# Ternary, windowed and rotary attention, recurrent mixing, feed-forward and low-rank expert layers

A Trainium2 kernel in raw Bass, and a series of changes to it. Each change is traced through the code, then its result is given.

The kernel keeps the whole residual `X` in SBUF as 16 blocks of 128 rows by 256 columns and runs a setup stage, four attention or mixing stages over it in place, and a final expert stage that stores the output. Setup loads the first constants and seven weight matrices, rounds those matrices to ternary values and prepares the masks. Each stage opens a block with one instruction stream per engine, and `steps` turns a per-engine list of pieces and block shifts into a software pipeline. SP issues the transfers, the Tensor engine writes PSUM banks, the Vector and Scalar engines evacuate them, and the Vector, Scalar and Pool engines normalise and prepare operands. Counting semaphores order every hand-over, and `Chain` makes the Vector engine wait for its own earlier results.

## The inputs

The reference program's inputs, by name, type and shape:

~~~text
x: float32 [16, 128, 256]
ctx_2048: float32 [16, 128, 256]
L0_attn_w_q: float32 [256, 256]
L0_attn_w_k: float32 [256, 256]
L0_attn_w_v: float32 [256, 256]
L0_attn_w_o: float32 [256, 256]
L0_xattn_w: float32 [256]
L0_xattn_u: float32 [256]
L0_ffn_w1: float32 [704, 256]
L0_ffn_w2: float32 [704, 256]
L0_ffn_w3: float32 [256, 704]
L1_attn_Wq: float32 [256, 256]
L1_attn_Wk: float32 [64, 256]
L1_attn_Wv: float32 [64, 256]
L1_attn_Wo: float32 [256, 256]
L1_xattn_Wq: float32 [512, 256]
L1_xattn_Wk: float32 [256, 64]
L1_xattn_Wv: float32 [256, 64]
L1_xattn_Wsk: float32 [256, 64]
L1_xattn_Wsv: float32 [256, 64]
L1_xattn_Wo: float32 [256, 256]
L1_ffn_W_base: float32 [256, 256]
L1_ffn_b_base: float32 [256]
L1_ffn_A_s: float32 [256, 16]
L1_ffn_B_s: float32 [16, 256]
L1_ffn_A_r: float32 [6, 256, 16]
L1_ffn_B_r: float32 [6, 16, 256]
L1_ffn_W_router: float32 [256, 6]
L1_ffn_b_router: float32 [6]
~~~

## The kernel

This version passes the check below. Parts that the changes do not touch are left out, as marked.

~~~python
from contextlib import ExitStack
import numpy as np
import concourse.bass as bass
from concourse import mybir
F32 = mybir.dt.float32
F16 = mybir.dt.float16
BF16 = mybir.dt.bfloat16
ALU = mybir.AluOpType
ACT = mybir.ActivationFunctionType
AX = mybir.AxisListType
P = 128
NB = 16
C = 256
HID = 704
HPAD = 768
NE, RANK = 6, 16
MAGIC = 12582912.0
LN_EPS = 1e-5
BIG = -1e30
QSCALE8 = float(1.0 / np.sqrt(np.float32(8.0)))
def wait(eng, sem, value):
    if isinstance(value, int):
        if value <= 0:
            return
    else:
        assert value.min_val > 0
    eng.wait_ge(sem, value)
# ... lines 28 to 33 left out
    def link(self, ins):
        self.n += 1
        ins.then_inc(self.sem, 1)
        self.eng.wait_ge(self.sem, self.done + self.n)
# ... lines 38 to 61 left out
ORDERS = {
# ... lines 63 to 122 left out
def setup_stage(nc, net, dram):
    with ExitStack() as ctx:
        sums = ctx.enter_context(nc.sbuf_tensor("abs_sums", [P, 7], F32))
        mean = ctx.enter_context(nc.sbuf_tensor("abs_means", [P, 7], F32))
        inv = ctx.enter_context(nc.sbuf_tensor("inv_means", [P, 7], F32))
        wa = ctx.enter_context(nc.sbuf_tensor("w_attn_f32", [P, 2, 4 * C], F32))
        w12 = ctx.enter_context(nc.sbuf_tensor("w12_f32", [P, 2, 2, HPAD], F32))
        w3 = ctx.enter_context(nc.sbuf_tensor("w3_f32", [P, 6, C], F32))
        masks = ctx.enter_context(nc.sbuf_tensor("masks_f32", [P, 5, P], F32))
        ps = ctx.enter_context(nc.psum_tensor("ps_sum", [P, 512], F32))
        sems = []
        def sem(name):
            sems.append(ctx.enter_context(nc.semaphore(name)))
            return sems[-1]
        s_ones = sem("ones_loaded")
        s_const = sem("const_loaded")
        s_wa = sem("w_attn_loaded")
        s_wf = sem("w_ffn_loaded")
        s_zero = sem("pads_zeroed")
        s_sums = sem("sums_ready")
        s_tot = sem("totals_ready")
        s_ch = sem("setup_dve_chain")
        s_rnd = sem("magic_ready")
        s_tern = sem("ternary_ready")
        ctx.callback(clear_semaphores, nc, sems)
        block = ctx.enter_context(nc.Block())
        consts = [(net.ident[:], dram["ident"]), (net.ident16[:], dram["ident16"]), (masks[:], dram["masks"])]
        @block.sync
        def _(sp):
            sp.dma_start(wa[:], dram["w_l0"]).then_inc(s_wa, 16)
            sp.dma_start(net.ones[:], dram["ones"]).then_inc(s_ones, 16)
            net.load_x(sp, 0)
            sp.wait_ge(s_zero, 3)
            sp.dma_start(w12[:, :, 0, 0:HID], dram["w1"]).then_inc(s_wf, 16)
            sp.dma_start(w12[:, :, 1, 0:HID], dram["w2"]).then_inc(s_wf, 16)
            sp.dma_start(w3[:, 0:5, :], dram["w3"][0:640].rearrange("(t p) n -> p t n", p=P)).then_inc(s_wf, 16)
            sp.dma_start(w3[0:64, 5, :], dram["w3"][640:704]).then_inc(s_wf, 16)
            for dst, src in consts:
                sp.dma_start(dst, src).then_inc(s_const, 16)
            sp.wait_ge(s_const, 16 * len(consts))
        @block.gpsimd
        def _(pool):
            pool.memset(w12[:, :, 0, HID:HPAD], 0.0).then_inc(s_zero, 1)
            pool.memset(w12[:, :, 1, HID:HPAD], 0.0).then_inc(s_zero, 1)
            pool.memset(w3[:, 5, :], 0.0).then_inc(s_zero, 1)
            pool.memset(net.mhalf[:], -0.5).then_inc(net.s_ready, 1)
# ... lines 169 to 171 left out
        def _(dve):
            ch = Chain(dve, s_ch, 0)
            def ternary(first, last):
                ch.link(dve.reciprocal(inv[:, first:last], mean[:, first:last]))
                for m in range(first, last):
                    src = mats[m][0]
                    ch.link(dve.tensor_scalar(src, src, inv[:, m:m + 1], 1.0, ALU.mult, ALU.min))
                    dve.tensor_scalar(src, src, -1.0, MAGIC, ALU.max, ALU.add).then_inc(s_rnd, 1)
            def abs_sums(first, last):
                for m in range(first, last):
                    dve.tensor_reduce(sums[:, m:m + 1], mats[m][0], AX.XY, ALU.add, apply_absolute_value=True).then_inc(s_sums, 1)
            dve.wait_ge(s_wa, 16)
            abs_sums(0, 4)
            dve.wait_ge(s_tot, 1)
            ch.link(dve.tensor_scalar(mean[:, 0:4], ps[:, 0:4], 1.0 / (C * C), 1e-5, ALU.mult, ALU.max))
            dve.tensor_copy(net.gain_l0[:], mean[:, 0:4])
            ternary(0, 4)
            dve.wait_ge(s_zero, 3)
            dve.wait_ge(s_wf, 4 * 16)
            abs_sums(4, 7)
            dve.wait_ge(s_const, 16 * len(consts))
            dve.tensor_copy(net.identb[:], net.ident[:])
            for dst, heads, m in ((net.cmask[:, 0], 4, 0), (net.cmask[:, 1], 4, 1), (net.xmask[:, 1], 4, 4)):
                dve.tensor_copy(dst.rearrange("p (h k) -> p h k", k=P), masks[:, m].unsqueeze(1).to_broadcast([P, heads, P]))
            dve.tensor_copy(net.xmask[:, 2].rearrange("p (h k) -> p h k", k=64), masks[:, 4, 0:64].unsqueeze(1).to_broadcast([P, 8, 64]))
            for m in range(2):
                dve.tensor_copy(net.xmask[:, 0].rearrange("p (j t e k) -> p j t e k", j=2, t=2, e=2)[:, :, :, m, :],
                                masks[:, 2 + m].rearrange("p (t k) -> p t k", t=2).unsqueeze(1).to_broadcast([P, 2, 2, 64]))
            dve.wait_ge(s_tot, 2)
            ch.link(dve.tensor_scalar(mean[:, 4:7], ps[:, 4:7], 1.0 / (C * HID), 1e-8, ALU.mult, ALU.add))
            ternary(4, 7)
        @block.tensor
        def _(pe):
            pe.wait_ge(s_sums, 4)
            pe.wait_ge(s_ones, 16)
            pe.matmul(ps[:, 0:4], net.ones[:], sums[:, 0:4], start=True, stop=True).then_inc(s_tot, 1)
            pe.wait_ge(s_sums, 7)
            pe.wait_ge(s_rnd, 4)
            pe.matmul(ps[:, 4:7], net.ones[:], sums[:, 4:7], start=True, stop=True).then_inc(s_tot, 1)
        @block.scalar
        def _(act):
            for m, (src, dst) in enumerate(mats):
                act.wait_ge(s_rnd, m + 1)
                act.activation(dst, src, ACT.Copy, bias=-MAGIC).then_inc(s_tern, 1)
            act.wait_ge(s_tern, 7)
class Kind:
# ... lines 218 to 240 left out
def steps(stage, engine, it, par, n):
    for name, arg, shift in ORDERS[stage, engine]:
        b = it + shift
        if isinstance(it, int) and not 0 <= b < n:
            continue
        yield name, arg, b, (par + shift) % 2
def attention_stage(nc, net, dram, kd):
    with ExitStack() as ctx:
        def sb(name, shape, dt=F32):
            return ctx.enter_context(nc.sbuf_tensor(f"{kd.name}_{name}", shape, dt))
        sems = []
        def sem(name):
            sems.append(ctx.enter_context(nc.semaphore(f"{kd.name}_{name}")))
            return sems[-1]
        X, d, NC_, NST, NQB, NKB, NH, NJ = net.X, kd.d, kd.nc, kd.nst, kd.nqb, kd.nkb, kd.nh, kd.nj
        SLOTS = 2 * kd.per_pv
        banks = [ctx.enter_context(nc.psum_tensor(f"{kd.name}_bank{i}", [P, 512], F32)) for i in range(8)]
# ... lines 258 to 287 left out
        if kd.l1a:
            r1 = sb("rope_a", [P, 40, 8])
            r2 = sb("rope_b", [P, 40, 8])
            qkf = sb("qk_f32", [P, 320])
        if kd.l1x:
            ctx_in = sb("ctx_in", [P, 2, C])
            ct = sb("ctxT", [P, 2, P])
            pf = sb("projections", [P, 512])
        s_const = sem("const_ready")
        s_var = sem("var_ready")
        s_rstd = sem("rstd_ready")
        s_f1 = sem("f1_chain")
        s_f3 = sem("f3_chain")
        s_xn = sem("xn_ready")
        s_xq = sem("xq_ready")
# ... lines 303 to 337 left out
        G = kd.groups
        NLO = {"l0": 4, "l1a": 6, "l1x": 12}[kd.name]
        NMD = 2 * NJ
        XC = 2 if kd.l1x else 1
# ... lines 342 to 349 left out
        KX = NKB // 2
        def k_slot(j, t, src=0):
            v = ks[:, j * KX:(j + 1) * KX, 64 * j + 8 * t:64 * j + 8 * t + 8]
            return v.rearrange("p (s e) d -> p s e d", e=XC)[:, :, src, :]
# ... lines 354 to 361 left out
        def _(sp):
            if kd.l0:
                for q in range(1, 4):
                    net.load_x(sp, q)
                for dst, src in net.late_loads:
                    sp.dma_start(dst, src).then_inc(net.s_late, 16)
            if kd.l1x:
                sp.dma_start(ctx_in[:, 0, :], dram["ctx"][0]).then_inc(s_ctx[0], 16)
            def run(it, par):
                for piece, c, b, bp in steps(kd.name, "sp", it, par, NB):
                    if piece == "F7" and kd.l1x and not (isinstance(b, int) and b + 1 == NB):
                        wait(sp, s_xtp, b)
                        src = dram["ctx"][bass.ds(b + 1, 1)].rearrange("o p c -> (o p) c")
                        sp.dma_start(ctx_in[:, 1 - bp, :], src).then_inc(s_ctx[1 - bp], 16)
                    if piece == "F8a" and kd.l1x:
                        sp.wait_ge(s_pf, b + 1)
                        wait(sp, s_v, b - 1)
                        for t in range(2):
                            dst, src = slice(64 - 64 * t, 128 - 64 * t), slice(64 * t, 64 * t + 64)
                            col = 448 - 384 * t
                            sp.dma_start(vf[dst, bp, t].rearrange("p g d -> p (g d)"), pf[src, col:col + 64]).then_inc(s_vd, 16)
                    if piece == "M":
                        sp.wait_ge(s_mt, b + 1)
                        for part in range(2):
                            for j in range(NJ):
                                row = 64 * j + kd.mrow + part
                                r0 = part * NH + j * 16
                                sp.dma_start(qt[row:row + 1, bp, :, :], mt[r0:r0 + 16, :]).then_inc(s_md, 16)
            looped_iterations(sp, run, -2, 4, NB - 2, NB + 1)
            sp.wait_ge(s_md, 16 * NMD * NB)
            if kd.l1x:
                sp.wait_ge(s_vd, 32 * NB)
        @block.gpsimd
        def _(pool):
            pool.memset(qs[:], 0.0).then_inc(s_const, 1)
            pool.memset(ks[:], 0.0).then_inc(s_const, 1)
            pool.memset(vs[:], 0.0).then_inc(s_const, 1)
            pool.memset(mm[:], 0.0).then_inc(s_const, 1)
            pool.wait_ge(s_const, 4)
            if kd.l0:
                pool.memset(ks[:, :, 64:66], 1.0).then_inc(s_const, 1)
            else:
                for j in range(2):
                    pool.memset(ks[:, j * KX:(j + 1) * KX, 64 * j + 32:64 * j + 34], 1.0).then_inc(s_const, 1)
                if kd.l1x:
                    for j in range(2):
                        pool.tensor_copy(qs[:, :, 64 * j + 34:64 * j + 40], net.alibi_q[:, :, j, :]).then_inc(s_const, 1)
                        pool.tensor_copy(ks[:, j * KX:(j + 1) * KX, 64 * j + 34:64 * j + 40],
                                         net.alibi_k[:]).then_inc(s_const, 1)
            pool.memset(vs[:].rearrange("p b g (t e) -> p b (g t) e", e=32)[:, :, :, d:d + 1], 1.0).then_inc(s_const, 1)
            def run(it, par):
                for piece, c, b, bp in steps(kd.name, "pool", it, par, NB):
                    if piece == "F1":
                        pool.wait_ge(s_var, b + 1)
                        pool.tensor_tensor(rstd[:, bp, :], ve[:, bp, :], net.mhalf[:], ALU.pow).then_inc(s_rstd, 1)
                    elif piece == "V":
                        pool.wait_ge(s_rope if kd.l0 else s_lo, (1 if kd.l0 else NLO) * (b + 1))
                        wait(pool, s_pv, (b - 1) * kd.npv)
                        if kd.l1x:
                            pool.wait_ge(s_vd, 32 * (b + 1))
                        for t in range(tiles):
                            one = net.ones[:, 0:1].unsqueeze(2).to_broadcast([P, nvs, d])
                            ins = pool.tensor_tensor(vs[:, bp, :, 32 * t:32 * t + d], vf[:, bp, t], one, ALU.mult)
                        ins.then_inc(s_v, 1)
            looped_iterations(pool, run, -2, 4, NB - 2, NB + 1)
        @block.vector
        def _(dve):
            dve.wait_ge(s_const, n_const)
            def quant_scale(ch, src, s4):
                ch.link(dve.tensor_reduce(s4[:, 0:1], src, AX.X, ALU.max, apply_absolute_value=True))
                ch.link(dve.tensor_scalar(s4[:, 1:2], s4[:, 0:1], 1e-5, 1.0 / 127.0, ALU.max, ALU.mult))
                ch.link(dve.reciprocal(s4[:, 2:3], s4[:, 1:2]))
            def run(it, par):
                for piece, c, b, bp in steps(kd.name, "dve", it, par, NB):
                    xb = X[:, bass.ds(b * C, C)]
                    if piece == "F1":
                        if kd.l0 and isinstance(b, int) and b in (0, 4):
                            dve.wait_ge(net.s_x[b // 4], 16 if b == 0 else 3 * 16)
                        ch = Chain(dve, s_f1, b * 2)
                        ch.link_apart(dve.bn_stats(stats[:], xb), net)
                        ch.link(dve.bn_aggr(mv[:, bp, :], stats[:]))
                        dve.tensor_scalar(ve[:, bp, :], mv[:, bp, 1:2], LN_EPS, None, ALU.add).then_inc(s_var, 1)
                    elif piece == "F3":
                        dve.wait_ge(s_rstd, b + 1)
                        if kd.l0:
# ... lines 447 to 450 left out
                            ch.link(dve.tensor_scalar(tq[:], xn[:], amax[:, bp, 2:3], 127.0, ALU.mult, ALU.min))
                            dve.tensor_scalar(tq[:], tq[:], -128.0, MAGIC, ALU.max, ALU.add).then_inc(s_xn, 1)
                        else:
                            wait(dve, s_xtp, b)
                            dve.tensor_scalar(xn[:], xb, mv[:, bp, 0:1], rstd[:, bp, :], ALU.subtract,
                                              ALU.mult).then_inc(s_xn, 1)
                    elif piece == "F8a":
                        dve.wait_ge(s_pf if kd.l1x else s_proj, b + 1)
                        wait(dve, s_g, b * G)
                        wait(dve, s_v, b - 1)
# ... lines 461 to 468 left out
                        elif kd.l1a:
# ... lines 470 to 475 left out
                            dve.tensor_tensor(qkf[:].rearrange("p (h d) -> p h d", d=8), r1[:], r2[:],
                                              ALU.add).then_inc(s_f8, 1)
                            dve.tensor_copy(vf[:, bp, 0], pj[:, 320:384].rearrange("p (g d) -> p g d", d=8)).then_inc(s_lo, 1)
                        else:
# ... lines 480 to 510 left out
                                for j in range(2):
                                    a = (0 if src == 0 else 384) + 32 * j
                                    kf = pf[:, a:a + 32].rearrange("p (s d) -> p s d", d=8)
                                    for t in (1, 3):
                                        dve.tensor_tensor(k_slot(j, t, src), kf, k_slot(j, 0, src),
                                                          ALU.subtract).then_inc(s_lo, 1)
                    elif piece == "S":
                        dve.wait_ge(s_s, b * NC_ + c + 1)
                        ps = b_s[c % 2]
                        if kd.l0:
                            dst, src = nm[:, 4 * c:4 * c + 4], ps[:].rearrange("p (h k) -> p h k", k=P)
                        elif kd.l1a:
                            v = nm[:].rearrange("p (j x) -> p x j", j=2)
                            dst, src = v[:, 2 * c:2 * c + 2, :], ps[:].rearrange("p (x j k) -> p x j k", x=2, j=2)
                        else:
                            v = nm[:].rearrange("p (j x) -> p x j", j=2)
                            dst, src = v[:, c, :], ps[:].rearrange("p (j k) -> p j k", j=2)
                        dve.tensor_reduce(dst, src, AX.X, ALU.max, negate=True).then_inc(s_max, 1)
                    elif piece == "M":
                        ch = Chain(dve, s_mch, b * 1)
                        dve.wait_ge(s_max, (b + 1) * NC_)
                        wait(dve, s_mtp, b)
                        ch.link(dve.tensor_copy(mm[:, 0:NH], nm[:]))
                        dve.tensor_tensor(mm[:, NH:2 * NH], nm[:], mm[:, 0:NH], ALU.subtract).then_inc(s_mm, 1)
                    elif piece == "G" and c % 2 == 1:
                        dve.wait_ge(s_g, b * G + c + 1)
# ... lines 537 to 550 left out
                    elif piece == "T3" and kd.l0:
# ... lines 552 to 554 left out
                        ch.link(dve.tensor_scalar(o[:], o[:], omax[:, 2:3], 127.0, ALU.mult, ALU.min))
                        dve.tensor_scalar(o[:], o[:], -128.0, MAGIC, ALU.max, ALU.add).then_inc(s_t3r, 1)
                        ch.link(dve.tensor_scalar(so[:], net.gain_l0[:, 3:4], omax[:, 1:2], None, ALU.mult))
                    elif piece == "T5":
                        dve.wait_ge(s_y, b + 1)
                        if kd.l0:
                            dve.scalar_tensor_tensor(out=xb, in0=b_tail[:, 256:512], scalar=so[:], in1=xb,
                                                     op0=ALU.mult, op1=ALU.add).then_inc(s_x, 1)
                        else:
                            dve.tensor_tensor(xb, b_tail[:, 256:512], xb, ALU.add).then_inc(s_x, 1)
            looped_iterations(dve, run, -2, 4, NB - 2, NB + 1)
            dve.wait_ge(s_x, NB)
        @block.scalar
        def _(act):
            act.wait_ge(s_const, n_const)
            def run(it, par):
                for piece, c, b, bp in steps(kd.name, "act", it, par, NB):
# ... lines 572 to 585 left out
                    elif piece == "F8a":
                        wait(act, s_g, b * G)
                        pj = b_proj[0]
                        if kd.l0:
                            act.wait_ge(s_rope, b + 1)
                            for n in range(2):
                                src = pj[:, 256 * n:256 * n + 256].rearrange("p (h d) -> p h d", d=16)
                                src = src.unsqueeze(2).to_broadcast([P, 16, 2, 16])
                                dst = q_slots[:, :, 0:2, :] if n == 0 else k_slots[:, :, 0:4:2, :]
                                act.activation(dst, src, ACT.Copy, scale=sc[:, bp, n:n + 1]).then_inc(s_hi, 1)
                        else:
                            if kd.l1a:
# ... lines 598 to 624 left out
                    elif piece == "M":
                        act.wait_ge(s_mtp, b + 1)
                        wait(act, s_md, 16 * NMD * b)
                        act.copy(mt[:], b_s[0][0:2 * NH, 0:64].bitcast(F16)).then_inc(s_mt, 1)
                    elif piece == "ST":
                        act.wait_ge(s_st, b * NST + c + 1)
# ... lines 631 to 647 left out
        def _(pe):
            pe.wait_ge(s_const, n_const)
            def run(it, par):
                for piece, c, b, bp in steps(kd.name, "pe", it, par, NB):
# ... lines 652 to 701 left out
                    elif piece == "S":
                        if c == 0:
                            pe.wait_ge(s_ga, (b + 1) * ((G + 1) // 2))
                            pe.wait_ge(s_gd, (b + 1) * (G // 2))
                            wait(pe, s_mt, b)
                        wait(pe, s_max, b * NC_ + c - 1)
                        ps = b_s[c % 2]
                        if kd.l0:
# ... lines 710 to 714 left out
                        elif kd.l1a:
                            for x in range(2):
                                blk = 2 * c + x
                                s = blk // 4
                                rhs = kt[:, bp, :, :].rearrange("p (j s) k -> p j s k", j=2)[:, :, s, :]
                                ins = pe.matmul(ps[:, 256 * x:256 * x + 256], qt[:, bp, blk, :], rhs,
                                                start=True, stop=True)
                        else:
                            s = c // 4
                            rhs = kt[:, bp, :, :].rearrange("p (j s e) k -> p j s (e k)", j=2, s=4)[:, :, s, :]
                            pe.matmul(ps[:], net.identb[:], net.xmask[:, 0, :], start=True, stop=False)
                            ins = pe.matmul(ps[:], qt[:, bp, c, :], rhs, start=False, stop=True)
                        ins.then_inc(s_s, 1)
                    elif piece == "M":
                        pe.wait_ge(s_mm, b + 1)
                        pe.transpose(b_s[0][:, 0:64].bitcast(F16), mm[:], net.ident16[:]).then_inc(s_mtp, 1)
                    elif piece == "ST":
                        if c == 0:
# ... lines 733 to 741 left out
                        elif kd.l1a:
                            g, j = c // 2, c % 2
                            ins = pe.matmul(ps[:], kt[:, bp, j * 4 + g, :],
                                            qt[:, bp, 4 * g:4 * g + 4, :].rearrange("p r q -> p (r q)"), start=True, stop=True)
                        else:
                            half, x = c // 6, c % 6
                            if x < 4:
                                g, j = 2 * half + x // 2, x % 2
                                pe.matmul(ps[:], net.identb[:], net.xmask[:, 1, :], start=True, stop=False)
                                ins = pe.matmul(ps[:], kt[:, bp, (j * 4 + g) * 2, :],
                                                qt[:, bp, 4 * g:4 * g + 4, :].rearrange("p r q -> p (r q)"), start=False, stop=True)
                            else:
                                g = 2 * half + x - 4
                                pe.matmul(ps[:], net.identb[:], net.xmask[:, 2, :], start=True, stop=False, skip_group_check=True)
                                for j in range(2):
                                    ins = pe.matmul(ps[:, 256 * j:256 * j + 256], kt[:, bp, (j * 4 + g) * 2 + 1, :],
                                                    qt[:, bp, 4 * g:4 * g + 4, 64:P], start=False, stop=j == 1,
                                                    skip_group_check=True)
                        ins.then_inc(s_st, 1)
                    elif piece == "PV":
# ... lines 762 to 784 left out
                    elif piece == "T1":
                        pe.wait_ge(s_oe, b * kd.nf + c + 1)
                        wait(pe, s_t2, b * kd.nf + c)
                        if c == 0:
                            wait(pe, s_x, b)
                        for r in range(4):
                            ins = pe.transpose(b_tail[:, P * r:P * r + P], ots[:, bp, c, P * r:P * r + P], net.ident[:])
# ... lines 792 to 810 left out
def mix_stage(nc, net, dram):
    NP, W, NM = NB // 2, 2 * P, HPAD // P
    with ExitStack() as ctx:
        def sb(name, shape, dt=F32):
            return ctx.enter_context(nc.sbuf_tensor(f"mix_{name}", shape, dt))
        sems = []
        def sem(name):
            sems.append(ctx.enter_context(nc.semaphore(f"mix_{name}")))
            return sems[-1]
        X = net.X
        banks = [ctx.enter_context(nc.psum_tensor(f"mix_bank{i}", [P, 512], F32)) for i in range(8)]
# ... lines 822 to 861 left out
        def _(sp):
            for c in range(2):
                sp.dma_start(ctx_in[:, c, :], dram["ctx"][c]).then_inc(s_ctx[c], 16)
            def run(it, par):
                for piece, c, i, ip in steps("mix", "sp", it, par, NP):
                    if piece == "W3" and not (isinstance(i, int) and i + 1 == NP):
                        n = 2 * i + c
                        sp.wait_ge(s_wtr, n + 1)
                        src = dram["ctx"][bass.ds(n + 2, 1)].rearrange("o p c -> (o p) c")
                        sp.dma_start(ctx_in[:, c, :], src).then_inc(s_ctx[c], 16)
            loop(sp, run)
        @block.gpsimd
        def _(pool):
            pool.wait_ge(net.s_late, 16 * len(net.late_loads))
            for c in range(2):
                pool.memset(om[:, c, :, 0:1], -1e38).then_inc(s_c, 1)
                pool.memset(kx[:, c, :, 0:1], -1e38).then_inc(s_c, 1)
            pool.memset(wx[:, :, 0:1], -1e38).then_inc(s_c, 1)
            pool.memset(st[:, :, 0:1], 0.0).then_inc(s_c, 1)
            def run(it, par):
                for piece, c, i, ip in steps("mix", "pool", it, par, NP):
                    n = 2 * i + c
                    if piece == "W1":
                        pool.wait_ge(s_var, n + 1)
                        pool.tensor_tensor(w_rstd[:, c, :], w_ve[:, c, :], net.mhalf[:], ALU.pow).then_inc(s_rstd, 1)
                    elif piece == "W5":
                        prev, now = om[:, c, :, 0:P], om[:, c, :, 1:P + 1]
                        pool.wait_ge(s_om, n + 1)
                        wait(pool, s_ex, n - 1)
                        pool.tensor_tensor(dif[:, c, 0], prev, now, ALU.subtract)
                        pool.tensor_tensor(dif[:, c, 1], kx[:, c, :, 1:P + 1], now, ALU.subtract)
                        pool.wait_ge(s_nm, n + 1)
                        pool.tensor_tensor(dif[:, c, 2], prev, nmax[:, c], ALU.subtract).then_inc(s_da, 1)
                    elif piece == "W7":
                        pool.wait_ge(s_ex, n + 1)
                        v = flat(vv[:, c])
                        pool.tensor_tensor(ex[:, c, 1], ex[:, c, 2], v, ALU.mult).then_inc(s_e2v, 1)
                        pool.tensor_tensor(ex[:, c, 4], ex[:, c, 5], v, ALU.mult).then_inc(s_ev, 1)
                    elif piece == "G1":
                        pool.wait_ge(s_gv, n + 1)
                        pool.tensor_tensor(g_rstd[:, c, :], g_ve[:, c, :], net.mhalf[:], ALU.pow).then_inc(s_gr, 1)
            loop(pool, run)
        @block.vector
        def _(dve):
            dve.wait_ge(net.s_late, 16 * len(net.late_loads))
            dve.wait_ge(s_c, 6)
            for h in range(2):
                ins = dve.tensor_copy(wx[:, h, 1:P + 1], w[:, h:h + 1].to_broadcast([P, P]))
            ins.then_inc(s_c, 1)
            dve.wait_ge(s_c, 7)
            def norm_stats(ch, xb, stats, mv, ve):
# ... lines 913 to 915 left out
            def run(it, par):
                for piece, c, i, ip in steps("mix", "dve", it, par, NP):
# ... lines 918 to 926 left out
                    elif piece == "W4":
                        dve.wait_ge(s_kv, n + 1)
                        wait(dve, s_da, n - 1)
                        dve.tensor_tensor_scan(flat(om[:, c])[:, 1:2 * P + 2], flat(wx[:])[:, 1:2 * P + 2],
                                               flat(kx[:, c])[:, 1:2 * P + 2], -1e38, ALU.add, ALU.max).then_inc(s_om, 1)
                    elif piece == "W5":
                        dve.wait_ge(s_om, n + 1)
# ... lines 934 to 943 left out
                    elif piece == "W9":
# ... lines 945 to 948 left out
                        dve.wait_ge(s_ev, n + 1)
                        dve.tensor_tensor(nd[:, c], nd[:, c], ex[:, c, 4:6], ALU.add).then_inc(s_nd, 1)
                    elif piece == "W10":
                        dve.wait_ge(s_nd, n + 1)
# ... lines 953 to 956 left out
                    elif piece == "W11":
                        dve.wait_ge(s_wy, n + 1)
                        dve.tensor_tensor(xb, b_wy[:, 0:C], xb, ALU.add).then_inc(s_wx, 1)
                    elif piece == "G1":
                        wait_apart(dve, s_wx, n + 1, net)
# ... lines 962 to 971 left out
                    elif piece == "HA":
# ... lines 973 to 975 left out
                        dve.scalar_tensor_tensor(out=hf[:, m % 2, :], in0=th[:, m % 2, :], scalar=1.0,
                                                 in1=b_h[m % 3][:, W:2 * W], op0=ALU.add, op1=ALU.mult).then_inc(s_hf, 1)
                    elif piece == "HB":
                        m, done = c, i * NM + c
                        dve.wait_ge(s_hh, done + 1)
                        dve.tensor_tensor(hp[:, ip, 1, m, :], hf[:, m % 2, :], hp[:, ip, 0, m, :], ALU.subtract).then_inc(s_hl, 1)
                    elif piece == "D":
                        dve.wait_ge(s_y, i + 1)
                        xb = X[:, bass.ds(i * 2 * C, 2 * C)]
                        dve.scalar_tensor_tensor(out=xb, in0=b_y[:], scalar=0.5, in1=xb, op0=ALU.mult, op1=ALU.add).then_inc(s_x, 1)
            loop(dve, run)
            dve.wait_ge(s_x, NP)
        @block.scalar
        def _(act):
            act.wait_ge(net.s_late, 16 * len(net.late_loads))
            def run(it, par):
                for piece, c, i, ip in steps("mix", "act", it, par, NP):
                    n = 2 * i + c
                    if piece == "W3":
                        act.wait_ge(s_wtr, n + 1)
                        wait(act, s_ev, n - 1)
# ... lines 997 to 1025 left out
        def _(pe):
            pe.wait_ge(net.s_late, 16 * len(net.late_loads))
            def run(it, par):
                for piece, c, i, ip in steps("mix", "pe", it, par, NP):
# ... lines 1030 to 1063 left out
                    elif piece == "D":
                        pe.wait_ge(s_hh, (i + 1) * NM)
                        pe.wait_ge(s_hl, (i + 1) * NM)
                        wait(pe, s_x, i)
                        for j in range(2):
                            for k in range(2 * NM):
# ... lines 1070 to 1073 left out
def moe_stage(nc, net, dram):
    NL = RANK * (NE + 1)
    with ExitStack() as ctx:
        def sb(name, shape, dt=F32):
            return ctx.enter_context(nc.sbuf_tensor(f"moe_{name}", shape, dt))
        sems = []
        def sem(name):
            sems.append(ctx.enter_context(nc.semaphore(f"moe_{name}")))
            return sems[-1]
        X = net.X
        b_x = ctx.enter_context(nc.psum_tensor("moe_ps_xT", [P, 512], F32))
        b_d = [ctx.enter_context(nc.psum_tensor(f"moe_down{i}", [P, 512], F32)) for i in range(4)]
        b_t = ctx.enter_context(nc.psum_tensor("moe_hT", [P, 512], F32))
# ... lines 1087 to 1106 left out
        def _(sp):
            def run(it, par):
                for piece, _, b, bp in steps("moe", "sp", it, par, NB):
                    if piece == "UP":
                        sp.wait_ge(s_o, b + 1)
                        sp.dma_start(dram["out"][bass.ds(b, 1)].rearrange("o p c -> (o p) c"), outb[:, bp, :]).then_inc(s_st[bp], 16)
            loop(sp, run)
            for q in range(2):
                sp.wait_ge(s_st[q], 16 * NB // 2)
        @block.gpsimd
        def _(pool):
            pool.memset(hw[:], 0.0).then_inc(s_c, 1)
            pool.wait_ge(s_c, 1)
            pool.memset(hw[:, NL:NL + 1], 1.0).then_inc(s_c, 1)
            def run(it, par):
                for piece, _, b, bp in steps("moe", "pool", it, par, NB):
                    if piece == "LN":
                        pool.wait_ge(s_var, b + 1)
                        pool.tensor_tensor(rstd[:, bp, :], ve[:, bp, :], net.mhalf[:], ALU.pow).then_inc(s_rstd, 1)
            loop(pool, run)
        @block.vector
        def _(dve):
            dve.wait_ge(s_c, 2)
            def run(it, par):
                for piece, _, b, bp in steps("moe", "dve", it, par, NB):
                    xb = X[:, bass.ds(b * C, C)]
                    down = b_d[bp]
                    if piece == "LN":
                        ch = Chain(dve, s_lnc, b * 2)
                        ch.link_apart(dve.bn_stats(stats[:], xb), net)
                        ch.link(dve.bn_aggr(mv[:, bp, :], stats[:]))
                        dve.tensor_scalar(ve[:, bp, :], mv[:, bp, 1:2], LN_EPS, None, ALU.add).then_inc(s_var, 1)
                    elif piece == "XN":
                        dve.wait_ge(s_rstd, b + 1)
                        wait(dve, s_tr, b)
                        dve.tensor_scalar(xn[:], xb, mv[:, bp, 0:1], rstd[:, bp, :], ALU.subtract, ALU.mult).then_inc(s_xn, 1)
                    elif piece == "LOGIT":
                        dve.wait_ge(s_d, b + 1)
                        wait(dve, s_eg, b)
                        ch = Chain(dve, s_g1, b * 1)
                        ch.link(dve.tensor_tensor(lg[:], down[:, NL:NL + NE], net.router_b[:], ALU.add))
                        dve.tensor_reduce(nmx[:], lg[:], AX.X, ALU.max, negate=True).then_inc(s_lg, 1)
                    elif piece == "GATE":
                        dve.wait_ge(s_eg, b + 1)
                        ch = Chain(dve, s_g2, b * 7)
                        ch.link(dve.reciprocal(rs[:], sm[:]))
                        ch.link(dve.tensor_scalar(gate[:], eg[:], rs[:], None, ALU.mult))
                        other = gate[:].unsqueeze(1).to_broadcast([P, NE, NE])
                        own = gate[:].unsqueeze(2).to_broadcast([P, NE, NE])
                        dve.tensor_tensor(above[:], other, own, ALU.is_gt)
                        ch.link(dve.tensor_tensor(equal[:], other, own, ALU.is_equal))
                        ch.link(dve.tensor_tensor(equal[:], equal[:], net.tri6[:], ALU.mult))
                        ch.link(dve.tensor_tensor(above[:], above[:], equal[:], ALU.add))
                        ch.link(dve.tensor_reduce(rank[:], above[:], AX.X, ALU.add))
                        ch.link(dve.scalar_tensor_tensor(out=sel[:], in0=rank[:], scalar=1.5, in1=gate[:], op0=ALU.is_lt, op1=ALU.mult))
                    elif piece == "LORA":
                        wait(dve, s_ht, b)
                        dve.tensor_copy(hw[:, 0:RANK], down[:, 0:RANK])
                        dve.tensor_tensor(hw[:, RANK:NL].rearrange("p (e r) -> p e r", r=RANK),
                                          down[:, RANK:NL].rearrange("p (e r) -> p e r", r=RANK),
                                          sel[:].unsqueeze(2).to_broadcast([P, NE, RANK]), ALU.mult).then_inc(s_hw, 1)
                    elif piece == "UP":
                        dve.wait_ge(s_up, b + 1)
                        wait(dve, s_st[bp], 8 * b - 8 * bp)
                        dve.tensor_tensor(outb[:, bp, :], b_d[2 + bp][:, 0:C], xb, ALU.add).then_inc(s_o, 1)
            loop(dve, run)
            dve.wait_ge(s_o, NB)
        @block.scalar
        def _(act):
            def run(it, par):
                for piece, _, b, bp in steps("moe", "act", it, par, NB):
                    if piece == "TR":
                        act.wait_ge(s_tr, b + 1)
                        wait(act, s_d, b)
                        act.copy(xt[:].rearrange("p a t -> p (a t)"), b_x[:, 0:C]).then_inc(s_xt, 1)
                    elif piece == "LOGIT":
                        act.wait_ge(s_lg, b + 1)
                        act.activation(eg[:], lg[:], ACT.Exp, bias=nmx[:], accum_out=sm[:]).then_inc(s_eg, 1)
                    elif piece == "LORA":
                        act.wait_ge(s_ht, b + 1)
                        wait(act, s_up, b)
                        act.copy(hwt[:], b_t[:, 0:P]).then_inc(s_hwt, 1)
            loop(act, run)
        @block.tensor
        def _(pe):
            def run(it, par):
                for piece, _, b, bp in steps("moe", "pe", it, par, NB):
                    if piece == "TR":
                        pe.wait_ge(s_xn, b + 1)
                        wait(pe, s_xt, b)
                        for a in range(2):
                            ins = pe.transpose(b_x[:, P * a:P * a + P], xn[:, P * a:P * a + P], net.ident[:])
                        ins.then_inc(s_tr, 1)
                    elif piece == "DOWN":
                        pe.wait_ge(s_xt, b + 1)
                        wait(pe, s_hw, b - 1)
                        wait(pe, s_o, b - 1)
                        for a in range(2):
                            pe.matmul(b_d[bp][:, 0:NL + NE], xt[:, a, :], net.w_moe[:, a, 0:NL + NE], start=a == 0, stop=a == 1)
                        for a in range(2):
                            ins = pe.matmul(b_d[2 + bp][:, 0:C], xt[:, a, :], net.w_moe[:, a, NL + NE:NL + NE + C],
                                            start=a == 0, stop=False, skip_group_check=True)
                        ins.then_inc(s_d, 1)
                    elif piece == "LORA":
                        pe.wait_ge(s_hw, b + 1)
                        wait(pe, s_hwt, b)
                        pe.transpose(b_t[:, 0:P], hw[:], net.ident[:]).then_inc(s_ht, 1)
                    elif piece == "UP":
                        pe.wait_ge(s_hwt, b + 1)
                        pe.matmul(b_d[2 + bp][:, 0:C], hwt[:], net.b_moe[:], start=False, stop=True,
                                  skip_group_check=True).then_inc(s_up, 1)
            loop(pe, run)
def build(nc, dram):
    with ExitStack() as ctx:
        net = Net()
        def sb(name, shape, dt=F32):
            return ctx.enter_context(nc.sbuf_tensor(name, shape, dt))
        net.X = sb("x_residual", [P, NB * C])
        net.ident, net.identb, net.ident16 = sb("ident", [P, P]), sb("ident_bf16", [P, P], BF16), sb("ident_f16", [P, P], F16)
        net.xmask, net.cmask = sb("window_masks", [P, 3, 512], BF16), sb("causal_masks", [P, 2, 512], BF16)
        net.ones, net.mhalf = sb("ones", [P, P]), sb("minus_half", [P, 1])
        net.rope_c, net.rope_s = sb("rope_cos", [P, 40, 8]), sb("rope_sin", [P, 40, 8])
        net.w_l0, net.gain_l0 = sb("w_l0_ternary", [P, 2, 4 * C], F16), sb("gain_l0", [P, 4])
        net.w12, net.w3 = sb("w12_ternary", [P, 2, 2, HPAD], F16), sb("w3_ternary", [P, HPAD // P, C], F16)
        net.w_l1a, net.wo_l1a = sb("w_l1a", [P, 2, 384]), sb("wo_l1a", [P, 2, C])
        net.w_l1x_c, net.w_l1x_x, net.wo_l1x = sb("w_l1x_ctx", [P, 2, 384]), sb("w_l1x_x", [P, 2, 384]), sb("wo_l1x", [P, 2, C])
        net.alibi_q, net.alibi_k = sb("alibi_q", [P, 16, 2, 6], F16), sb("alibi_k", [P, 8, 6], F16)
        net.wkv_wu = sb("wkv_w_u", [P, 4])
        net.w_moe, net.b_moe = sb("w_moe", [P, 2, RANK * (NE + 1) + NE + C]), sb("b_moe", [P, C])
        net.router_b, net.tri6 = sb("router_bias", [P, NE]), sb("lower_index", [P, NE, NE])
        net.dve_idle = sb("dve_idle", [P, 1])
        net.s_ready = ctx.enter_context(nc.semaphore("net_ready"))
        net.s_x = [ctx.enter_context(nc.semaphore(name)) for name in ("x_begin_loaded", "x_rest_loaded")]
        net.s_late = ctx.enter_context(nc.semaphore("late_loads_done"))
        net.late_loads = [(net.wkv_wu[:], dram["wkv_wu"]), (net.rope_c[:], dram["rope_c"]), (net.rope_s[:], dram["rope_s"]),
                          (net.w_l1a[:], dram["w_l1a"]), (net.wo_l1a[:], dram["wo_l1a"]),
                          (net.w_l1x_c[:], dram["w_l1x_c"]), (net.w_l1x_x[:], dram["w_l1x_x"]), (net.wo_l1x[:], dram["wo_l1x"]),
                          (net.alibi_q[:], dram["alibi_q"]), (net.alibi_k[:], dram["alibi_k"]),
                          (net.w_moe[:], dram["w_moe"]), (net.b_moe[:], dram["b_moe"]),
                          (net.router_b[:], dram["router_b"]), (net.tri6[:], dram["tri6"])]
        def load_x(sp, q):
            sp.dma_start(net.X[:, q * 4 * C:(q + 1) * 4 * C].rearrange("p (b c) -> p b c", c=C),
                         dram["x"][4 * q:4 * q + 4].rearrange("b p c -> p b c")).then_inc(net.s_x[min(q, 1)], 16)
        net.load_x = load_x
        setup_stage(nc, net, dram)
        attention_stage(nc, net, dram, Kind("l0"))
        mix_stage(nc, net, dram)
        attention_stage(nc, net, dram, Kind("l1a"))
        attention_stage(nc, net, dram, Kind("l1x"))
# ... lines 1256 to 1292 left out
def kernel(**inputs):
# ... lines 1294 to 1325 left out
    dram = {k[:-3]: nc.dram_tensor(k, v.shape, mybir.dt.from_np(v.dtype), kind="ExternalInput").ap()
            for k, v in arrays.items()}
    dram["out"] = nc.dram_tensor("out_dram", (NB, P, C), F32, kind="ExternalOutput").ap()
# ... lines 1329 to 1331 left out
~~~

## The check

Each version is built for the chip and then run in the instruction-level simulator with its race detector on. The run must end, and the outputs must be finite and agree with the reference within bounds. A version can fail by a data race (a PSUM bank conflict among them), a semaphore race, a deadlock, NaN or inf, wrong values, a read of memory that it has not written, or a refusal by the build. The simulator fills memory that was never written with NaN and refuses most reads of bytes that still belong to an earlier tile.

## Change 1, to the kernel above

This one passes the check and is taken as given; a later change starts from it.

~~~diff
--- before.py
+++ after.py
@@ -435,8 +435,6 @@
                 for piece, c, b, bp in steps(kd.name, "dve", it, par, NB):
                     xb = X[:, bass.ds(b * C, C)]
                     if piece == "F1":
-                        if kd.l0 and isinstance(b, int) and b in (0, 4):
-                            dve.wait_ge(net.s_x[b // 4], 16 if b == 0 else 3 * 16)
                         ch = Chain(dve, s_f1, b * 2)
                         ch.link_apart(dve.bn_stats(stats[:], xb), net)
                         ch.link(dve.bn_aggr(mv[:, bp, :], stats[:]))
~~~

## Change 2, to the kernel above

~~~diff
--- before.py
+++ after.py
@@ -987,7 +987,6 @@
             dve.wait_ge(s_x, NP)
         @block.scalar
         def _(act):
-            act.wait_ge(net.s_late, 16 * len(net.late_loads))
             def run(it, par):
                 for piece, c, i, ip in steps("mix", "act", it, par, NP):
                     n = 2 * i + c
~~~

The change removes the Scalar engine's opening wait on `net.s_late` in `mix_stage`. Two things are to be checked: whether every read of a late-loaded buffer by the Scalar engine in `mix_stage` is ordered after that load by another semaphore, and whether later stages' reads of buffers in `net.late_loads` are ordered after their loads by the waits that remain on other engines.

In `l0`, SP issues the 14 transfers of `net.late_loads` before `looped_iterations`, and only then the M transfers from `mt[r0:r0 + 16, :]` into a row of `qt`. Sixteen source rows, landing as 16 runs of 128 in that row of `qt`, spread each M transfer over all 16 DMA engines. The Trainium skill's page "DMA: Bandwidth & Descriptors" says that an engine's increment lands only after every earlier write from that engine. The Scalar engine itself runs `wait(act, s_md, 16 * NMD * b)` in `l0`. At `b = 1` only block 0's NMD transfers can supply that count, because block 1's need `s_mt` at 2, which the copy behind this wait raises. So the Scalar engine enters `mix_stage` with all 14 loads landed.

Pool, Vector and Tensor keep their own waits for 14 × 16 = 224, a value only the complete set reaches. Later, Pool copies `net.alibi_q` and `net.alibi_k`, Tensor reads `net.w_moe` and `net.b_moe`, and Vector reads `net.router_b` and `net.tri6`. Scalar pieces of `moe_stage` read no late buffer. Each of these readers follows its own wait.

Verdict: it passes the check.

Result: the version passed the check.

## Change 3, to the kernel above

~~~diff
--- before.py
+++ after.py
@@ -146,7 +146,8 @@
         s_tern = sem("ternary_ready")
         ctx.callback(clear_semaphores, nc, sems)
         block = ctx.enter_context(nc.Block())
-        consts = [(net.ident[:], dram["ident"]), (net.ident16[:], dram["ident16"]), (masks[:], dram["masks"])]
+        consts = [(net.ones[:], dram["ones"]), (net.ident[:], dram["ident"]), (net.ident16[:], dram["ident16"]),
+                  (masks[:], dram["masks"])]
         @block.sync
         def _(sp):
             sp.dma_start(wa[:], dram["w_l0"]).then_inc(s_wa, 16)
~~~

The change adds `net.ones` to `consts`, so that buffer is loaded once under `s_ones` and once more under `s_const`. Two things are to be checked: whether the second write of `net.ones` is ordered against the first load and the matmuls reading it, and whether every wait on `s_const` for `16 * len(consts)` matches the number of transfers that increment it.

`sp.dma_start(net.ones[:], dram["ones"]).then_inc(s_ones, 16)` writes `net.ones` first. The loop `for dst, src in consts` now writes the same buffer again from the same queue. Between the two, SP executes one wait, `sp.wait_ge(s_zero, 3)`, which counts Pool memsets. Only the Tensor engine waits on `s_ones`. The Trainium skill's page on DMA states that descriptors of one queue start in order but that a later one may finish its write before an earlier one, so the queue alone does not order the two writes. The two writes of `net.ones` are therefore unordered: a data race.

The matmuls hold a second fault, since they wait on `s_ones` and never on `s_const`, so the second write is unordered with their reads too. The write pair is met first because it is already unordered when SP issues the second load. Both loads carry the same constants, so a chip would still hold ones.

For `s_const`, four transfers add 64, and both waits ask for `16 * len(consts)` = 64. That count matches.

Verdict: it fails with a data race.

Result: the version failed with a data race.

~~~text
RaceCondition: Single-core race (core 0)
WRITE(ones) without proper synchronization with prior op WRITE(ones) that updates ones_loaded to 16, but this WRITE only waited on ones_loaded >= 0. Both are SDMA packets (numbered per (queue, engine) ring, over the whole run, in the order their producers registered them): prior is packets on HWDGE queue of SP (qSPDynamicHW) engines 0,1,2,3,4,5,6,7,8,9,10,11,12,13,14,15 (#1 on engine 0); current is packets on HWDGE queue of SP (qSPDynamicHW) engines 0,1,2,3,4,5,6,7,8,9,10,11,12,13,14,15 (#7 on engine 0): same ring (engine 0), but no packet from #1 up to (not including) #7 carries DMB or WB, an [cut]
[cut]
~~~

## Change 4, to the kernel above

~~~diff
--- before.py
+++ after.py
@@ -203,7 +203,7 @@
         @block.tensor
         def _(pe):
             pe.wait_ge(s_sums, 4)
-            pe.wait_ge(s_ones, 16)
+            pe.wait_ge(s_const, 16)
             pe.matmul(ps[:, 0:4], net.ones[:], sums[:, 0:4], start=True, stop=True).then_inc(s_tot, 1)
             pe.wait_ge(s_sums, 7)
             pe.wait_ge(s_rnd, 4)
~~~

The change makes the Tensor engine wait for `s_const` to reach 16, instead of `s_ones`, before its first matmul in `setup_stage`. Two things are to be checked: whether `s_const` at 16 implies that the load of `net.ones` has landed, and whether 16 identifies a definite completed transfer when the three loads in `consts` all increment `s_const`.

The load of `net.ones` increments `s_ones`, which nothing now waits for. SP issues it before the three loads of `consts`, each 128 partitions wide and so spread over 16 DMA engines. By the Trainium skill's DMA page, an engine's increment lands only after every earlier write from that engine. One `s_const` increment thus vouches for that engine's share of `net.ones`, and for no other engine's. The load is covered only if 16 means one increment from each of the 16 engines.

SP issues `ident`, `ident16` and `masks` back to back, with no wait between them, and all three add to `s_const`, which ends at 48. An engine that runs ahead can contribute three increments. Five such engines and one more increment make 16 while ten engines have posted nothing. The value 16 can be reached by the first transfer alone or by a mixture with the later ones, so `pe.wait_ge(s_const, 16)` names no definite completion. The first matmul may then read rows of `net.ones` that are not yet written.

Verdict: it fails with a semaphore race.

Result: the version failed with a semaphore race.

~~~text
SemaphoreRace: PE (I-126) waits for semaphore $105 const_loaded >= 16, which can be met by SP (I-60) (incremented it to 16) and also by SP (I-62) (incremented it to 48): on hardware the wait may pass after either.
~~~

## Change 5, to the kernel above

~~~diff
--- before.py
+++ after.py
@@ -191,12 +191,12 @@
             abs_sums(4, 7)
             dve.wait_ge(s_const, 16 * len(consts))
             dve.tensor_copy(net.identb[:], net.ident[:])
-            for dst, heads, m in ((net.cmask[:, 0], 4, 0), (net.cmask[:, 1], 4, 1), (net.xmask[:, 1], 4, 4)):
+            for dst, heads, m in ((net.cmask[:, 0], 4, 0), (net.cmask[:, 1], 4, 1), (net.xmask[:, 0], 4, 4)):
                 dve.tensor_copy(dst.rearrange("p (h k) -> p h k", k=P), masks[:, m].unsqueeze(1).to_broadcast([P, heads, P]))
-            dve.tensor_copy(net.xmask[:, 2].rearrange("p (h k) -> p h k", k=64), masks[:, 4, 0:64].unsqueeze(1).to_broadcast([P, 8, 64]))
+            dve.tensor_copy(net.xmask[:, 1].rearrange("p (h k) -> p h k", k=64), masks[:, 4, 0:64].unsqueeze(1).to_broadcast([P, 8, 64]))
             for m in range(2):
-                dve.tensor_copy(net.xmask[:, 0].rearrange("p (j t e k) -> p j t e k", j=2, t=2, e=2)[:, :, :, m, :],
-                                masks[:, 2 + m].rearrange("p (t k) -> p t k", t=2).unsqueeze(1).to_broadcast([P, 2, 2, 64]))
+                dve.tensor_copy(net.xmask_q[:].rearrange("p (t e k) -> p t e k", t=2, e=2)[:, :, m, :],
+                                masks[:, 2 + m].rearrange("p (t k) -> p t k", t=2))
             dve.wait_ge(s_tot, 2)
             ch.link(dve.tensor_scalar(mean[:, 4:7], ps[:, 4:7], 1.0 / (C * HID), 1e-8, ALU.mult, ALU.add))
             ternary(4, 7)
@@ -293,6 +293,7 @@
             ctx_in = sb("ctx_in", [P, 2, C])
             ct = sb("ctxT", [P, 2, P])
             pf = sb("projections", [P, 512])
+            masked = sb("masked_scores", [P, 2, 2, 256])
         s_const = sem("const_ready")
         s_var = sem("var_ready")
         s_rstd = sem("rstd_ready")
@@ -514,17 +515,22 @@
                                     for t in (1, 3):
                                         dve.tensor_tensor(k_slot(j, t, src), kf, k_slot(j, 0, src),
                                                           ALU.subtract).then_inc(s_lo, 1)
+                    elif piece == "S" and kd.l1x:
+                        wait(dve, s_max, b * NC_ + c)
+                        wait_apart(dve, s_s, b * NC_ + c + 1, net)
+                        for j in range(2):
+                            ins = dve.tensor_tensor_reduce(masked[:, c % 2, j, :], b_s[c % 2][:, 256 * j:256 * j + 256],
+                                                           net.xmask_q[:], -1.0, 3e38, ALU.add, ALU.min,
+                                                           nm[:, 16 * j + c:16 * j + c + 1])
+                        ins.then_inc(s_max, 1)
                     elif piece == "S":
                         dve.wait_ge(s_s, b * NC_ + c + 1)
                         ps = b_s[c % 2]
                         if kd.l0:
                             dst, src = nm[:, 4 * c:4 * c + 4], ps[:].rearrange("p (h k) -> p h k", k=P)
-                        elif kd.l1a:
+                        else:
                             v = nm[:].rearrange("p (j x) -> p x j", j=2)
                             dst, src = v[:, 2 * c:2 * c + 2, :], ps[:].rearrange("p (x j k) -> p x j k", x=2, j=2)
-                        else:
-                            v = nm[:].rearrange("p (j x) -> p x j", j=2)
-                            dst, src = v[:, c, :], ps[:].rearrange("p (j k) -> p j k", j=2)
                         dve.tensor_reduce(dst, src, AX.X, ALU.max, negate=True).then_inc(s_max, 1)
                     elif piece == "M":
                         ch = Chain(dve, s_mch, b * 1)
@@ -722,8 +728,7 @@
                         else:
                             s = c // 4
                             rhs = kt[:, bp, :, :].rearrange("p (j s e) k -> p j s (e k)", j=2, s=4)[:, :, s, :]
-                            pe.matmul(ps[:], net.identb[:], net.xmask[:, 0, :], start=True, stop=False)
-                            ins = pe.matmul(ps[:], qt[:, bp, c, :], rhs, start=False, stop=True)
+                            ins = pe.matmul(ps[:], qt[:, bp, c, :], rhs, start=True, stop=True)
                         ins.then_inc(s_s, 1)
                     elif piece == "M":
                         pe.wait_ge(s_mm, b + 1)
@@ -747,12 +752,12 @@
                             half, x = c // 6, c % 6
                             if x < 4:
                                 g, j = 2 * half + x // 2, x % 2
-                                pe.matmul(ps[:], net.identb[:], net.xmask[:, 1, :], start=True, stop=False)
+                                pe.matmul(ps[:], net.identb[:], net.xmask[:, 0, :], start=True, stop=False)
                                 ins = pe.matmul(ps[:], kt[:, bp, (j * 4 + g) * 2, :],
                                                 qt[:, bp, 4 * g:4 * g + 4, :].rearrange("p r q -> p (r q)"), start=False, stop=True)
                             else:
                                 g = 2 * half + x - 4
-                                pe.matmul(ps[:], net.identb[:], net.xmask[:, 2, :], start=True, stop=False, skip_group_check=True)
+                                pe.matmul(ps[:], net.identb[:], net.xmask[:, 1, :], start=True, stop=False, skip_group_check=True)
                                 for j in range(2):
                                     ins = pe.matmul(ps[:, 256 * j:256 * j + 256], kt[:, bp, (j * 4 + g) * 2 + 1, :],
                                                     qt[:, bp, 4 * g:4 * g + 4, 64:P], start=False, stop=j == 1,
@@ -1223,7 +1228,8 @@
             return ctx.enter_context(nc.sbuf_tensor(name, shape, dt))
         net.X = sb("x_residual", [P, NB * C])
         net.ident, net.identb, net.ident16 = sb("ident", [P, P]), sb("ident_bf16", [P, P], BF16), sb("ident_f16", [P, P], F16)
-        net.xmask, net.cmask = sb("window_masks", [P, 3, 512], BF16), sb("causal_masks", [P, 2, 512], BF16)
+        net.xmask, net.cmask = sb("window_masks", [P, 2, 512], BF16), sb("causal_masks", [P, 2, 512], BF16)
+        net.xmask_q = sb("window_mask_queries", [P, 256])
         net.ones, net.mhalf = sb("ones", [P, P]), sb("minus_half", [P, 1])
         net.rope_c, net.rope_s = sb("rope_cos", [P, 40, 8]), sb("rope_sin", [P, 40, 8])
         net.w_l0, net.gain_l0 = sb("w_l0_ternary", [P, 2, 4 * C], F16), sb("gain_l0", [P, 4])
~~~

The change moves the `l1x` mask of piece S from a matmul into a Vector `tensor_tensor_reduce` that adds `net.xmask_q`, and renumbers the planes of `net.xmask`. Two things are to be checked: whether the reduce leaves the negated masked row maximum in the `nm` columns that M reads, and whether writes to `masked` and reads of `b_s` are ordered by `s_max` and `s_s`.

The new call reduces `b_s[c % 2][:, 256 * j:256 * j + 256]` plus `net.xmask_q[:]` with `-1.0, 3e38, ALU.add, ALU.min`: the sum is negated and its minimum taken from 3e38, which is the negated maximum. It lands in `nm[:, 16 * j + c:16 * j + c + 1]`, the columns that `"p (j x) -> p x j"` addressed. `net.xmask_q` is laid out `(t e k)`, one `j` half of the old plane 0, and is added to both halves. ST's planes move from 1 and 2 to 0 and 1 where written and where read. M and ST therefore see the same masking.

Each piece raises `s_max` once, on its second reduction. `wait(dve, s_max, b * NC_ + c)` requires every earlier piece, so both `masked` slots are finished, and nothing reads them. The count `b * NC_ + c + 1` on `s_s` follows the score matmul. The Tensor engine refills a bank at `s_max` `b * NC_ + c - 1`, when the reduction that read it two pieces back is done. M waits for `(b + 1) * NC_`, hence for all columns.

Verdict: it passes the check.

Result: the version passed the check.

## Change 6, on top of change 5

~~~diff
--- before.py
+++ after.py
@@ -908,7 +908,6 @@
             loop(pool, run)
         @block.vector
         def _(dve):
-            dve.wait_ge(net.s_late, 16 * len(net.late_loads))
             dve.wait_ge(s_c, 6)
             for h in range(2):
                 ins = dve.tensor_copy(wx[:, h, 1:P + 1], w[:, h:h + 1].to_broadcast([P, P]))
@@ -992,7 +991,6 @@
             dve.wait_ge(s_x, NP)
         @block.scalar
         def _(act):
-            act.wait_ge(net.s_late, 16 * len(net.late_loads))
             def run(it, par):
                 for piece, c, i, ip in steps("mix", "act", it, par, NP):
                     n = 2 * i + c
~~~

The change removes the opening waits on `net.s_late` from the Vector and Scalar engines in `mix_stage`. Two things are to be checked: whether the Vector wait for `s_c` at 6 orders its reads of late-loaded data, including `w`, after those loads, and whether every Scalar read of late-loaded data follows a semaphore from an engine that waited on `net.s_late`.

Pool still opens `mix_stage` with `pool.wait_ge(net.s_late, 16 * len(net.late_loads))`, which is 14 × 16 = 224. Its increments of `s_c` come behind that wait: two memsets in each of two trips, then one on `wx` and one on `st`, six in all. `dve.wait_ge(s_c, 6)` needs every one of them, and the copies reading `w` stand after it. The Vector engine's later reads, such as `net.router_b` and `net.tri6`, follow in the same stream, so all are ordered.

The Scalar engine's order comes from its own wait in `l0`, `wait(act, s_md, 16 * NMD * b)`. At `b = 1` it needs all increments of block 0's M transfers; block 1's are issued only after the copy behind this wait. SP issues those transfers after the 14 late loads, and their 16 source rows, landing as 16 runs of 128 in a row of `qt`, use all 16 DMA engines. The Trainium skill's DMA page has each engine's increment land after every earlier write from that engine. All late loads have therefore landed before the Scalar engine reaches `mix_stage`.

Verdict: it passes the check.

Result: the version passed the check.

## Change 7, on top of change 1

~~~diff
--- before.py
+++ after.py
@@ -134,7 +134,6 @@
         def sem(name):
             sems.append(ctx.enter_context(nc.semaphore(name)))
             return sems[-1]
-        s_ones = sem("ones_loaded")
         s_const = sem("const_loaded")
         s_wa = sem("w_attn_loaded")
         s_wf = sem("w_ffn_loaded")
@@ -146,18 +145,19 @@
         s_tern = sem("ternary_ready")
         ctx.callback(clear_semaphores, nc, sems)
         block = ctx.enter_context(nc.Block())
-        consts = [(net.ident[:], dram["ident"]), (net.ident16[:], dram["ident16"]), (masks[:], dram["masks"])]
+        consts = [(net.ones[:], dram["ones"]), (net.ident[:], dram["ident"]), (net.ident16[:], dram["ident16"]),
+                  (masks[:], dram["masks"])]
         @block.sync
         def _(sp):
             sp.dma_start(wa[:], dram["w_l0"]).then_inc(s_wa, 16)
-            sp.dma_start(net.ones[:], dram["ones"]).then_inc(s_ones, 16)
+            sp.dma_start(*consts[0]).then_inc(s_const, 16)
             net.load_x(sp, 0)
             sp.wait_ge(s_zero, 3)
             sp.dma_start(w12[:, :, 0, 0:HID], dram["w1"]).then_inc(s_wf, 16)
             sp.dma_start(w12[:, :, 1, 0:HID], dram["w2"]).then_inc(s_wf, 16)
             sp.dma_start(w3[:, 0:5, :], dram["w3"][0:640].rearrange("(t p) n -> p t n", p=P)).then_inc(s_wf, 16)
             sp.dma_start(w3[0:64, 5, :], dram["w3"][640:704]).then_inc(s_wf, 16)
-            for dst, src in consts:
+            for dst, src in consts[1:]:
                 sp.dma_start(dst, src).then_inc(s_const, 16)
             sp.wait_ge(s_const, 16 * len(consts))
         @block.gpsimd
@@ -203,7 +203,7 @@
         @block.tensor
         def _(pe):
             pe.wait_ge(s_sums, 4)
-            pe.wait_ge(s_ones, 16)
+            pe.wait_ge(s_const, 16)
             pe.matmul(ps[:, 0:4], net.ones[:], sums[:, 0:4], start=True, stop=True).then_inc(s_tot, 1)
             pe.wait_ge(s_sums, 7)
             pe.wait_ge(s_rnd, 4)
@@ -435,6 +435,8 @@
                 for piece, c, b, bp in steps(kd.name, "dve", it, par, NB):
                     xb = X[:, bass.ds(b * C, C)]
                     if piece == "F1":
+                        if kd.l0 and isinstance(b, int) and b in (0, 4):
+                            dve.wait_ge(net.s_x, 16 if b == 0 else 4 * 16)
                         ch = Chain(dve, s_f1, b * 2)
                         ch.link_apart(dve.bn_stats(stats[:], xb), net)
                         ch.link(dve.bn_aggr(mv[:, bp, :], stats[:]))
@@ -1234,7 +1236,7 @@
         net.router_b, net.tri6 = sb("router_bias", [P, NE]), sb("lower_index", [P, NE, NE])
         net.dve_idle = sb("dve_idle", [P, 1])
         net.s_ready = ctx.enter_context(nc.semaphore("net_ready"))
-        net.s_x = [ctx.enter_context(nc.semaphore(name)) for name in ("x_begin_loaded", "x_rest_loaded")]
+        net.s_x = ctx.enter_context(nc.semaphore("x_loaded"))
         net.s_late = ctx.enter_context(nc.semaphore("late_loads_done"))
         net.late_loads = [(net.wkv_wu[:], dram["wkv_wu"]), (net.rope_c[:], dram["rope_c"]), (net.rope_s[:], dram["rope_s"]),
                           (net.w_l1a[:], dram["w_l1a"]), (net.wo_l1a[:], dram["wo_l1a"]),
@@ -1244,7 +1246,7 @@
                           (net.router_b[:], dram["router_b"]), (net.tri6[:], dram["tri6"])]
         def load_x(sp, q):
             sp.dma_start(net.X[:, q * 4 * C:(q + 1) * 4 * C].rearrange("p (b c) -> p b c", c=C),
-                         dram["x"][4 * q:4 * q + 4].rearrange("b p c -> p b c")).then_inc(net.s_x[min(q, 1)], 16)
+                         dram["x"][4 * q:4 * q + 4].rearrange("b p c -> p b c")).then_inc(net.s_x, 16)
         net.load_x = load_x
         setup_stage(nc, net, dram)
         attention_stage(nc, net, dram, Kind("l0"))
~~~

The change counts the `net.ones` load on `s_const` with the other constants, merges the two `net.s_x` semaphores into one, and has F1 of `l0` wait on it. Two things are to be checked: whether `s_const` at 16 can only mean that `net.ones` has landed, and whether `net.s_x` at 16 can only mean that quarter 0 of `X` has landed.

`consts` now holds four transfers, all counted on `s_const`, which ends at 64. SP issues `consts[0]`, the load of `net.ones`, then quarter 0, waits only for `s_zero`, issues four weight loads, and then `consts[1:]`. No wait on `s_const` separates the first load counted on it from the other three. The Trainium skill's DMA page says that each participating DMA engine posts its own +1, and that a count shared by transfers in flight can be filled by early completions of the later ones. Four engines that have finished all four transfers make 16 while twelve may still be writing `net.ones`. So `pe.wait_ge(s_const, 16)` can be met by the first load or by a mixture: a semaphore race ahead of the first matmul.

`net.s_x` gets 16 per quarter. SP issues quarters 1 to 3 in `l0`, after `sp.wait_ge(s_const, 16 * len(consts))`, and the increments of `consts[1:]`, which that wait counts, land after quarter 0's writes on each engine. There 16 means quarter 0. That wait lies a stage later, so the setup race comes first.

Verdict: it fails with a semaphore race.

Result: the version failed with a semaphore race.

~~~text
SemaphoreRace: PE (I-126) waits for semaphore $103 const_loaded >= 16, which can be met by SP (I-53) (incremented it to 16) and also by SP (I-62) (incremented it to 64): on hardware the wait may pass after either.
~~~
